# A change to a kernel

A Trainium2 kernel in Tile for eight cores. Each change is traced through the code before it is run; then its result is given, and at the end why.

## The inputs

From the reference program:

~~~python
kernel_name = 'mk_adj_resnorm_d4_adj_r2_f84c0d'
~~~

The reference program's inputs, by name, type and shape, before any split over the cores:

~~~text
x: bfloat16 [4096, 128]
adj: bfloat16 [4096, 4096]
L0_gnn_w_global: bfloat16 [1]
L0_gnn_w_local: bfloat16 [4096]
L0_gnn_W_agg: bfloat16 [128, 128]
L1_gnn_H_v: bfloat16 [128, 1]
L2_gnn_W1: bfloat16 [128, 16]
L2_gnn_W2: bfloat16 [16, 128, 128]
L2_gnn_b: bfloat16 [16, 128]
L3_gnn_W: bfloat16 [128, 128]
L3_gnn_b: bfloat16 [128]
~~~

## The kernel

This version passes the check below. Lines that stand in the diff are not repeated here, as marked.

~~~python
import concourse.bass as bass
from concourse import mybir
from concourse.masks import make_identity
AF = mybir.ActivationFunctionType
OP = mybir.AluOpType
AX = mybir.AxisListType
# ... lines 7 to 20 stand in the diff
def kernel(tc, ins, outs):
    nc = tc.nc
    pid = nc.sync.partition_id()
    with tc.sbuf_pool(name="const", bufs=1) as cp, tc.sbuf_pool(name="work", bufs=1) as wk, \
            tc.psum_pool(name="psum", bufs=1) as pp:
        with tc.manual_schedule():
            body(tc, nc, pid, ins, outs, cp, wk, pp)
def body(tc, nc, pid, ins, outs, cp, wk, pp):
    x, adj, out = ins["x"], ins["adj"], outs[0]
    act, dve, pool, pe, sp = nc.scalar, nc.vector, nc.gpsimd, nc.tensor, nc.sync
    A = cp.tile([128, 8, 4, 512], BF, name="A")
    AT = cp.tile([128, 32, 512], BF, name="AT")
    MK = cp.tile([128, 2, 32, 256], BF, name="MK")
# ... lines 34 to 50 stand in the diff
    b2 = cp.tile([16, 128], BF, name="b2")
    w3 = cp.tile([128, 128], BF, name="w3")
    hb = cp.tile([128, 128], BF, name="hb")
# ... lines 54 to 63 stand in the diff
        for h in range(2):
            eng = act if h and r == 0 else sp
            eng.dma_start(out=A[:, r, 2 * h:2 * h + 2, c0:c1], in_=ar[:, h, :, 512 * r + c0:512 * r + c1])
    def load_x(u0, u1):
# ... lines 68 to 93 stand in the diff
    sp.dma_start(out=b3[:], in_=ins["L3_gnn_b"][:].partition_broadcast(128))
    sp.dma_start(out=w2[:], in_=ins["L2_gnn_W2"].rearrange("k c f -> c k f"))
# ... lines 96 to 101 stand in the diff
    dve.memset(ZE[:, 0, 0:2], 0.0)
    dve.memset(ones[:], 1.0)
# ... lines 104 to 196 stand in the diff
            mv = wk.tile([128, n, 2], F32, name=name + "mv")
            rs = wk.tile([128, n], F32, name=name + "rs")
            nm = wk.tile([128, n], F32, name=name + "nm")
            for i, b in enumerate(bs):
                dve.bn_stats(st[:, i], y[:, b])
            for i in range(n):
                dve.bn_aggr(mv[:, i], st[:, i])
            return mv, rs, nm
        def ln_rstd(mv, rs):
            act.activation(rs[:], mv[:, :, 1], AF.Ln, bias=epst[:, 0:1])
            act.activation(rs[:], rs[:], AF.Exp, scale=-0.5)
        def ln_shift(mv, rs, nm):
            dve.scalar_tensor_tensor(nm[:], mv[:, :, 0], -1.0, rs[:], OP.mult, OP.mult)
        def ln_apply(dst, y, bs, rs, nm, engines):
            for i, b in enumerate(bs):
                e = engines[i]
                if e == "a":
                    act.activation(dst(b), y[:, b], AF.Identity, scale=rs[:, i:i + 1], bias=nm[:, i:i + 1])
# ... lines 215 to 243 stand in the diff
        x3f = x1f
        ob = wk.tile([128, 4, 128], BF, name="ob")
        y2 = wk.tile([128, 4, 128], F32, name="y2")
        y3 = y4 = y2
        rec = wk.tile([128, 4], F32, name="rec")
        nT = wk.tile([16, 512], BF, name="nT")
        x2T = wk.tile([128, 512], BF, name="x2T")
        yb = wk.tile([128, 512], BF, name="yb")
        base3 = wk.tile([128, 4, 128], F32, name="base3")
        rsum = wk.tile([128, 4], F32, name="rsum")
        okq = wk.tile([128, 2, 2], BF, name="okq")
# ... lines 255 to 293 stand in the diff
                pe.matmul(ck[:], lhsT=ones_b[:], rhs=okq[:, h, q:q + 1],
                          start=(h == 0 and q == 0), stop=(h == 1 and q == 1), skip_group_check=True)
        def residual1(h):
            for q in range(2):
# ... lines 298 to 314 stand in the diff
            nb = spreads[h, g] = bank(4 + g % 3, [128, 4, 256], BF, "nb")
            for i in range(4):
                for q in range(2):
# ... lines 318 to 395 stand in the diff
                mrow = fb.tile([128, 4], F32, name="mrow")
                dgt = fb.tile([128, 128], F32, name="dgt")
                rm = fb.tile([128, 4], F32, name="rm")
                ef = fb.tile([128, 4, 128], BF, name="ef")
                eT = fb.tile([128, 4, 128], BF, name="eT")
                xs32 = xs[:].rearrange("p u q f -> p (u q f)").bitcast(F32)
                acc = xs32[:, 0:516].rearrange("p (b f) -> p b f", b=4)
                zf = xs32[:, 516:1028].rearrange("p (b f) -> p b f", b=4)
                pen = xs32[:, 1028:1540].rearrange("p (b f) -> p b f", b=4)
                sP = bank(4, [128, 128], F32, "sP")
                tP = bank(5, [128, 4, 128], BF, "tP")
# ... lines 407 to 413 stand in the diff
                    for i in range(4):
                        dve.tensor_tensor(zf[:, i], a[:, i], sP[:], OP.mult)
                    dve.tensor_tensor(zf, zf, pen, OP.add)
                dve.memset(mrow[:], -1e38)
                dve.memset(acc, 0.0)
                with tc.For_i(0, 8, 1) as r:
                    for b in range(4):
                        true_logits(r, b)
                        dve.tensor_reduce(rm[:], zf, AX.X, OP.max)
                        dve.tensor_tensor(mrow[:], mrow[:], rm[:], OP.max)
                dve.tensor_scalar(mrow[:], mrow[:], -1.0, None, OP.mult)
                with tc.For_i(0, 8, 1) as r:
                    for b in range(4):
                        true_logits(r, b)
                        for i in range(4):
                            act.activation(ef[:, i], zf[:, i], AF.Exp, bias=mrow[:, i:i + 1])
                            pe.transpose(tP[:, i], ef[:, i], idb[:])
                        dve.tensor_copy(eT[:], tP[:])
                        xv = x1_all[:, b // 2, bass.ds(r, 1), b % 2, :].rearrange("p r f -> p (r f)")
                        for i in range(4):
                            pe.matmul(oP[i // 2][:, i % 2, 0:129], lhsT=eT[:, i], rhs=xv,
                                      start=(i % 2 == 0), stop=True, skip_group_check=True)
                        for h in range(2):
                            dve.tensor_tensor(acc[:, 2 * h:2 * h + 2], acc[:, 2 * h:2 * h + 2], oP[h][:, :, 0:129], OP.add)
                dve.tensor_scalar(mrow[:], acc[:, :, 128], 1e-30, None, OP.max)
# ... lines 439 to 449 stand in the diff
                for g in range(4):
                    spread(0, g)
                    scale_x(0, g)
# ... lines 453 to 459 stand in the diff
        acc2 = [bank(h, [128, 2, 256], F32, f"acc{h}") for h in range(2)]
        def node_bias(h):
            for q in range(2):
# ... lines 463 to 542 stand in the diff
            sp.dma_start(out=outr[h], in_=o_all[:, h])
~~~

## The check

Each version is built for the chip and then run in the instruction-level simulator with its race detector on. The run must end, and the outputs must be finite and agree with the reference within bounds. A version can fail by a data race, a semaphore race, a deadlock, NaN or inf, wrong values, a read of memory that it has not written, or a refusal by the build. The simulator fills memory that was never written with NaN and refuses most reads of bytes that still belong to an earlier tile. Tile gives a tile its slot at its first write; tiles of one tag take their slots in the order in which the code first writes them, while other ready work may be reordered; a deadlock over slots is found when the kernel is built.

## Change 1, to the kernel above

~~~diff
--- before.py
+++ after.py
@@ -7,14 +7,13 @@
 ET = mybir.EngineType
 BF = mybir.dt.bfloat16
 F32 = mybir.dt.float32
-U16 = mybir.dt.uint16
 I32 = mybir.dt.int32
 EPS = 1e-5
 RING = ("core_a", "core_b", "hbm")
 SUM_LO, SUM_HI = 0.007, 8000.0
 POOL_MUL = ((0, 1, 2), (0, 1, 2))
 DVE_MUL = ((), (3, 4))
-SPLIT_Z = (6, 7)
+SPLIT_Z = (0, 1, 2, 3, 4)
 GATHER = "R p q f -> S p R q f"
 def input_shard_spec():
     return {"adj": (RING, None), "L0_gnn_w_local": (RING,)}
@@ -34,17 +33,16 @@
     ZE = cp.tile([128, 2, 32, 256], BF, name="ZE")
     xs = cp.tile([128, 16, 2, 128], BF, name="xs")
     xo = cp.tile([128, 4, 128], BF, name="xo")
-    sc_all = cp.tile([128, 8, 4], F32, name="sc_all")
+    sc_all = cp.tile([128, 2, 8, 2], F32, name="sc_all")
     x1_all = cp.tile([128, 2, 8, 2, 129], BF, name="x1_all")
     z_all = cp.tile([128, 2, 8, 2, 129], BF, name="z_all")
     def as_rows(t):
         return t[:].rearrange("p h r q f -> p (h r q f)")[:, 0:4096].rearrange(
             "p (h r q f) -> p h r q f", h=2, r=8, q=2)
     x3_all, o_all = as_rows(x1_all), as_rows(z_all)
-    scr = ZE[:, 1].rearrange("p t i -> p (t i)")
-    scf32 = scr.bitcast(F32)
-    base = scf32[:, 0:512].rearrange("p (b f) -> p b f", b=4)
-    sB = scf32[:, 512:1024]
+    scf32 = ZE[:, 1].rearrange("p t i -> p (t i)").bitcast(F32)
+    base = scf32[:, 2048:2560].rearrange("p (b f) -> p b f", b=4)
+    sB = scf32[:, 2560:3072]
     wagg = cp.tile([128, 128], BF, name="wagg")
     w1 = cp.tile([128, 16], BF, name="w1")
     w2 = cp.tile([128, 16, 128], BF, name="w2")
@@ -54,10 +52,12 @@
     b3 = cp.tile([128, 128], BF, name="b3")
     wl = cp.tile([128, 4], BF, name="wl")
     wg = cp.tile([128, 1], BF, name="wg")
-    wlB = cp.tile([128, 512], BF, name="wlB")
     def bank(i, shape, dt, name):
         return pp.tile(shape, dt, name=name, tag=f"b{i}")
-    act.preload_act_table_set("natural_log_exp_and_others")
+    def blocks(h):
+        return (2 * h, 2 * h + 1)
+    def cols(h):
+        return slice(256 * h, 256 * h + 256)
     xr = x.rearrange("(u p q) f -> p u q f", u=16, q=2)
     ar = adj.rearrange("(h p q) j -> p h q j", h=2, q=2)
     def load_a(r, c0=0, c1=512):
@@ -68,26 +68,25 @@
         sp.dma_start(out=xs[:, u0:u1], in_=xr[:, u0:u1])
     load_a(0, 0, 256)
     load_a(0, 256, 512)
-    load_x(0, 2)
+    act.preload_act_table_set("natural_log_exp_and_others")
     load_a(1)
-    load_x(2, 4)
+    load_x(0, 4)
     sp.dma_start(out=wl[:].rearrange("p (h q) -> p h q", h=2),
                  in_=ins["L0_gnn_w_local"].rearrange("(h p q) -> p h q", h=2, q=2))
     sp.dma_start(out=wg[:], in_=ins["L0_gnn_w_global"][:].partition_broadcast(128))
-    sp.dma_start(out=wlB[:], in_=ins["L0_gnn_w_local"][:].partition_broadcast(128))
     load_a(2)
     load_x(4, 8)
     load_a(3)
     load_x(8, 12)
     load_a(4)
     load_x(12, 16)
+    load_a(5)
+    load_a(6)
+    load_a(7)
     sp.dma_start(out=xo[:].rearrange("p (h q) f -> p h q f", h=2),
                  in_=x[bass.ds(pid * 512, 512), :].rearrange("(h p q) f -> p h q f", h=2, q=2))
-    load_a(5)
     sp.dma_start(out=wagg[:], in_=ins["L0_gnn_W_agg"][:, :])
     sp.dma_start(out=hb[:], in_=ins["L1_gnn_H_v"][:, :].rearrange("f o -> (o f)").partition_broadcast(128))
-    load_a(6)
-    load_a(7)
     sp.dma_start(out=w3[:], in_=ins["L3_gnn_W"][:, :])
     sp.dma_start(out=w1[:], in_=ins["L2_gnn_W1"][:, :])
     sp.dma_start(out=b2[:], in_=ins["L2_gnn_b"][:, :])
@@ -96,6 +95,7 @@
     idb = cp.tile([128, 128], BF, name="idb")
     idf = cp.tile([128, 128], F32, name="idf")
     ones = cp.tile([128, 128], F32, name="ones")
+    ones_b = cp.tile([128, 1], BF, name="ones_b")
     epst = cp.tile([128, 1], F32, name="epst")
     x1b = wk.tile([128, 4, 129], BF, name="x1b")
     zb = wk.tile([128, 4, 129], BF, name="zb")
@@ -104,93 +104,19 @@
     dve.memset(epst[:], EPS)
     make_identity(nc, idb[:])
     make_identity(nc, idf[:])
+    pool.memset(ones_b[:], 1.0)
     pool.memset(x1b[:, :, 128:129], 1.0)
     pool.memset(zb[:, :, 128:129], 1.0)
     warm = bank(1, [128, 512], F32, "warm")
     for i in range(5):
         pe.matmul(warm[:], lhsT=ZE[:, 0, 0, 0:128], rhs=ZE[:, 0, 0:2, :].rearrange("p t i -> p (t i)"), start=True, stop=True)
-    with tc.collective(replica_groups=[list(range(8))], sems=9,
+    with tc.collective(replica_groups=[list(range(8))], sems=10,
                        shared_outs=[sc_all[:], x1_all[:], z_all[:]]) as cc:
         sems = iter(cc.sems)
         def send(dst, src, pat=GATHER):
             sem = next(sems)
             inc = cc.remote_dma_broadcast_einops(dst, src, remote_sem=sem, repeat=pat)
             return lambda: cc.wait_inc(sem, inc, acquire=[dst])
-        sg = wk.tile([128, 5], F32, name="sg")
-        s = wk.tile([128, 4], F32, name="s")
-        s2 = wk.tile([128, 4], F32, name="s2")
-        hc = wk.tile([128, 128], F32, name="hc")
-        hm = wk.tile([128, 1], F32, name="hm")
-        gb = wk.tile([128, 512], BF, name="gb")
-        w3T = wk.tile([128, 128], BF, name="w3T")
-        y = wk.tile([128, 4, 128], F32, name="y")
-        g = bank(0, [128, 512], F32, "g")
-        def transposes(u):
-            p = bank(4 + u % 4, [128, 2, 4, 128], BF, "tp")
-            for q in range(2):
-                for b in range(4):
-                    pe.transpose(p[:, q, b, :], A[:, u // 2, b, 256 * (u % 2) + q:256 * (u % 2) + 256:2], idb[:])
-            dst = AT[:, 2 * u:2 * u + 2, :].rearrange("p k (b i) -> p k b i", b=4)
-            if u < 15:
-                act.copy(dst, p[:])
-            else:
-                act.copy(dst[:, 0], p[:, 0])
-                dve.tensor_copy(dst[:, 1], p[:, 1])
-        def layer0(u):
-            for q in range(2):
-                pe.matmul(g[:], lhsT=xs[:, u, q, :], rhs=AT[:, 2 * u + q, :],
-                          start=(u == 0 and q == 0), stop=(u == 15 and q == 1))
-        def mask(r):
-            for h in range(2):
-                mk, at = MK[:, h, 4 * r:4 * r + 4], AT[:, 4 * r:4 * r + 4, 256 * h:256 * h + 256]
-                if r in POOL_MUL[h] + DVE_MUL[h]:
-                    dve.tensor_scalar(mk, at, 0.0, None, OP.not_equal)
-                else:
-                    dve.tensor_scalar(mk, at, 0.0, -1.0, OP.is_equal, OP.mult)
-        def sigmoids(step):
-            if step == 0:
-                dve.tensor_scalar(sg[:, 0:4], wl[:], -1.0, 87.0, OP.mult, OP.min)
-                dve.tensor_scalar(sg[:, 4:5], wg[:], -1.0, 87.0, OP.mult, OP.min)
-                dve.tensor_scalar(sB.rearrange("p (h q i) -> p h q i", h=2, q=2),
-                                  wlB[:].rearrange("p (h i q) -> p h q i", h=2, q=2), -1.0, 87.0, OP.mult, OP.min)
-            elif step == 1:
-                act.activation(sg[:], sg[:], AF.Exp)
-                act.activation(sB, sB, AF.Exp)
-            else:
-                dve.tensor_scalar(sg[:], sg[:], 1.0, None, OP.add)
-                dve.reciprocal(sg[:], sg[:])
-                dve.tensor_scalar(s[:], sg[:, 0:4], sg[:, 4:5], None, OP.mult)
-                dve.tensor_scalar(s2[:], s[:], -1.0, 2.0, OP.mult, OP.add)
-                dve.tensor_scalar(sB, sB, 1.0, None, OP.add)
-                dve.reciprocal(sB, sB)
-                dve.tensor_scalar(sB, sB, sg[:, 4:5], None, OP.mult)
-        for u in range(16):
-            r = u // 2
-            transposes(u)
-            if u >= 2:
-                layer0(u - 2)
-            if u % 2 == 0 and r >= 1:
-                mask(r - 1)
-            if u in (5, 7, 9):
-                sigmoids((u - 5) // 2)
-            if u == 13:
-                dve.tensor_reduce(hm[:], hb[:], AX.X, OP.add)
-                dve.tensor_scalar(hm[:], hm[:], 1.0 / 128, None, OP.mult)
-                dve.tensor_scalar(hc[:], hb[:], hm[:, 0:1], None, OP.subtract)
-                for b in range(4):
-                    pool.tensor_scalar(base[:, b], xo[:, b], s2[:, b:b + 1], 0.0, OP.mult, OP.add)
-        layer0(14)
-        layer0(15)
-        pa = [bank(1 + h, [128, 2, 128], F32, f"pa{h}") for h in range(2)]
-        for h in range(2):
-            cols = slice(256 * h, 256 * h + 256)
-            dve.tensor_tensor(gb[:, cols], g[:, cols], sB[:, cols], OP.mult)
-            for q in range(2):
-                b = 2 * h + q
-                pe.matmul(pa[h][:, q], lhsT=gb[:, b * 128:(b + 1) * 128], rhs=wagg[:],
-                          start=(q == 0), stop=True, skip_group_check=True)
-        for h in range(2):
-            dve.scalar_tensor_tensor(y[:, 2 * h:2 * h + 2], pa[h][:], 0.0, base[:, 2 * h:2 * h + 2], OP.max, OP.add)
         def ln_stats(y, bs, name):
             n = len(bs)
             st = wk.tile([128, n, 6], F32, name=name + "st")
@@ -215,29 +141,127 @@
                 else:
                     eng = dve if e == "v" else pool
                     eng.tensor_scalar(dst(b), y[:, b], rs[:, i:i + 1], nm[:, i:i + 1], OP.mult, OP.add)
+        sg = wk.tile([128, 5], F32, name="sg")
+        s = wk.tile([128, 4], F32, name="s")
+        s2 = wk.tile([128, 4], F32, name="s2")
+        hc = wk.tile([128, 128], F32, name="hc")
+        hm = wk.tile([128, 1], F32, name="hm")
+        gb = wk.tile([128, 512], BF, name="gb")
+        w3T = wk.tile([128, 128], BF, name="w3T")
+        y = wk.tile([128, 4, 128], F32, name="y")
+        g_ps = bank(0, [128, 512], F32, "g_ps")
+        def slots(u):
+            t = 16 * (u % 2) + 2 * (u // 2)
+            return slice(t, t + 2)
+        def transposes(u):
+            p = bank(4 + u % 4, [128, 2, 4, 128], BF, "tp")
+            for q in range(2):
+                for b in range(4):
+                    pe.transpose(p[:, q, b, :], A[:, u // 2, b, 256 * (u % 2) + q:256 * (u % 2) + 256:2], idb[:])
+            dst = AT[:, slots(u)].rearrange("p k (b i) -> p k b i", b=4)
+            if u < 15:
+                act.copy(dst, p[:])
+            else:
+                act.copy(dst[:, 0], p[:, 0])
+                dve.tensor_copy(dst[:, 1], p[:, 1])
+        def layer0(u):
+            for q in range(2):
+                pe.matmul(g_ps[:], lhsT=xs[:, u, q, :], rhs=AT[:, slots(u)][:, q, :],
+                          start=(u == 0 and q == 0), stop=(u == 15 and q == 1))
+        def mask(u):
+            grp = slots(u).start // 4
+            for h in range(2):
+                mk, at = MK[:, h, slots(u)], AT[:, slots(u), cols(h)]
+                if grp in POOL_MUL[h] + DVE_MUL[h]:
+                    dve.tensor_scalar(mk, at, 0.0, None, OP.not_equal)
+                else:
+                    dve.tensor_scalar(mk, at, 0.0, -1.0, OP.is_equal, OP.mult)
+        for u in range(16):
+            transposes(u)
+            if u >= 2:
+                layer0(u - 2)
+            if 2 <= u <= 14:
+                mask(u - 2)
+            if u == 5:
+                dve.tensor_scalar(sg[:, 0:4], wl[:], -1.0, 87.0, OP.mult, OP.min)
+                dve.tensor_scalar(sg[:, 4:5], wg[:], -1.0, 87.0, OP.mult, OP.min)
+            if u == 7:
+                act.activation(sg[:], sg[:], AF.Exp)
+            if u == 8:
+                dve.tensor_scalar(sg[:], sg[:], 1.0, None, OP.add)
+                dve.reciprocal(sg[:], sg[:])
+                dve.tensor_scalar(s[:], sg[:, 0:4], sg[:, 4:5], None, OP.mult)
+                dve.tensor_scalar(s2[:], s[:], -1.0, 2.0, OP.mult, OP.add)
+            if u == 10:
+                ps = bank(1, [128, 512], F32, "ps")
+                for b in range(4):
+                    pe.transpose(ps[:, 128 * b:128 * b + 128], s[:, b:b + 1].to_broadcast([128, 128]), idf[:])
+            if u == 11:
+                act.copy(sB, ps[:])
+        for b in range(4):
+            pool.tensor_scalar(base[:, b], xo[:, b], s2[:, b:b + 1], 0.0, OP.mult, OP.add)
+        dve.tensor_reduce(hm[:], hb[:], AX.X, OP.add)
+        dve.tensor_scalar(hm[:], hm[:], 1.0 / 128, None, OP.mult)
+        dve.tensor_scalar(hc[:], hb[:], hm[:, 0:1], None, OP.subtract)
+        layer0(14)
+        layer0(15)
         x1f = wk.tile([128, 4, 128], F32, name="x1f")
         sco = wk.tile([128, 4], F32, name="sco")
         junk = wk.tile([128, 4, 128], BF, name="junk")
         sraw = wk.tile([128, 4], F32, name="sraw")
-        ball = (0, 1, 2, 3)
-        mv0, rs0, nm0 = ln_stats(y, ball, "l0")
-        ln_rstd(mv0, rs0)
-        for b in range(4):
-            dve.tensor_tensor_reduce(junk[:, b], y[:, b], hc[:], 1.0, 0.0, OP.mult, OP.add, sraw[:, b:b + 1])
-        dve.tensor_tensor(sco[:], sraw[:], rs0[:], OP.mult)
-        w_sc = send(sc_all[:], sco[:], "R p b -> S p R b")
-        ln_shift(mv0, rs0, nm0)
-        ln_apply(lambda b: x1b[:, b, 0:128], y, ball, rs0, nm0, "vava")
-        w_x1 = [send(x1_all[:, h], x1b[:, 2 * h:2 * h + 2]) for h in range(2)]
-        mask(7)
-        for i, b in enumerate(ball):
-            pool.tensor_scalar(x1f[:, b], y[:, b], rs0[:, i:i + 1], nm0[:, i:i + 1], OP.mult, OP.add)
-        w_sc()
+        pa = [bank(1 + h, [128, 2, 128], F32, f"pa{h}") for h in range(2)]
+        scf = sc_all[:].rearrange("p h r q -> p (h r q)")
+        def gate(h):
+            dve.tensor_tensor(gb[:, cols(h)], g_ps[:, cols(h)], sB[:, cols(h)], OP.mult)
+            for q in range(2):
+                b = 2 * h + q
+                pe.matmul(pa[h][:, q], lhsT=gb[:, b * 128:(b + 1) * 128], rhs=wagg[:],
+                          start=(q == 0), stop=True, skip_group_check=True)
+        def stats0(h):
+            dve.scalar_tensor_tensor(y[:, 2 * h:2 * h + 2], pa[h][:], 0.0, base[:, 2 * h:2 * h + 2], OP.max, OP.add)
+            return ln_stats(y, blocks(h), f"l0{h}")
+        def scores(h, mv, rs):
+            ln_rstd(mv, rs)
+            for b in blocks(h):
+                dve.tensor_tensor_reduce(junk[:, b], y[:, b], hc[:], 1.0, 0.0, OP.mult, OP.add, sraw[:, b:b + 1])
+            dve.tensor_tensor(sco[:, 2 * h:2 * h + 2], sraw[:, 2 * h:2 * h + 2], rs[:], OP.mult)
+            return send(sc_all[:, h], sco[:, 2 * h:2 * h + 2], "R p q -> S p R q")
+        def rows1(h, mv, rs, nm):
+            ln_shift(mv, rs, nm)
+            ln_apply(lambda b: x1b[:, b, 0:128], y, blocks(h), rs, nm, "va")
+            return send(x1_all[:, h], x1b[:, 2 * h:2 * h + 2])
+        def logits(h, g):
+            for t in range(4 * g, 4 * g + 4):
+                at = AT[:, t].rearrange("p (h i) -> p h i", h=2)
+                if g in SPLIT_Z:
+                    dve.tensor_scalar(ZE[:, h, t], at[:, h], scf[:, t:t + 1], 60.0, OP.mult, OP.min)
+                elif h == 0:
+                    dve.tensor_scalar(ZE[:, :, t], at, scf[:, t:t + 1], 60.0, OP.mult, OP.min)
+        def exps(h, g):
+            ze = ZE[:, h, 4 * g:4 * g + 4]
+            act.activation(ze, ze, AF.Exp)
+        def mul_mask(eng, h, g):
+            ze = ZE[:, h, 4 * g:4 * g + 4]
+            eng.tensor_tensor(ze, ze, MK[:, h, 4 * g:4 * g + 4], OP.mult)
+        gate(0)
+        gate(1)
+        ln0 = stats0(0)
+        w_sc = [scores(0, *ln0[:2])]
+        w_x1 = [rows1(0, *ln0)]
+        ln1 = stats0(1)
+        w_sc[0]()
+        w_sc.append(scores(1, *ln1[:2]))
+        logits(0, 0)
+        exps(0, 0)
+        w_x1.append(rows1(1, *ln1))
+        w_sc[1]()
         for w in w_x1:
             w()
         tw = bank(3, [128, 128], BF, "tw")
         pe.transpose(tw[:], w3[:], idb[:])
         act.copy(w3T[:], tw[:])
+        for h, ln in enumerate((ln0, ln1)):
+            ln_apply(lambda b: x1f[:, b], y, blocks(h), ln[1], ln[2], "pp")
         x2b = wk.tile([128, 4, 128], BF, name="x2b")
         x2f = wk.tile([128, 4, 128], F32, name="x2f")
         x3b = wk.tile([128, 4, 128], BF, name="x3b")
@@ -255,39 +279,23 @@
         oki = wk.tile([1, 1], I32, name="oki")
         u_sb = wk.tile([128, 4, 4, 256], BF, name="u_sb")
         node = wk.tile([128, 2, 16], BF, name="node")
-        scf = sc_all[:].rearrange("p r b -> p (r b)")
+        x1v = x1_all[:].rearrange("p h r q f -> p (h r q) f")
+        zv = z_all[:].rearrange("p h r q f -> p (h r q) f")
+        x3v = x3_all.rearrange("p h r q f -> p (h r q) f")
         num = [bank(h, [128, 2, 256], F32, f"num{h}") for h in range(2)]
-        def logits(h, r):
-            for t in range(4 * r, 4 * r + 4):
-                at = AT[:, t].rearrange("p (h i) -> p h i", h=2)
-                if r in SPLIT_Z:
-                    dve.tensor_scalar(ZE[:, h, t], at[:, h], scf[:, t:t + 1], 60.0, OP.mult, OP.min)
-                elif h == 0:
-                    dve.tensor_scalar(ZE[:, :, t], at, scf[:, t:t + 1], 60.0, OP.mult, OP.min)
-        def exps(h, r):
-            ze = ZE[:, h, 4 * r:4 * r + 4]
-            act.activation(ze, ze, AF.Exp)
-        def mul_mask(eng, h, r):
-            ze = ZE[:, h, 4 * r:4 * r + 4]
-            eng.tensor_tensor(ze, ze, MK[:, h, 4 * r:4 * r + 4], OP.mult)
         started = set()
-        def attend(src, h, rs_, stop=False):
-            for r in rs_:
-                for b in range(4):
+        def attend(src, h, gs, stop=False):
+            for g in gs:
+                for t in range(4 * g, 4 * g + 4):
                     for q in range(2):
-                        pe.matmul(num[h][:, q, 0:129], lhsT=src[:, h, 4 * r + b, 128 * q:128 * q + 128],
-                                  rhs=x1_all[:, b // 2, r, b % 2, :],
-                                  start=(h not in started), stop=(stop and r == rs_[-1] and b == 3), skip_group_check=True)
+                        pe.matmul(num[h][:, q, 0:129], lhsT=src[:, h, t, 128 * q:128 * q + 128], rhs=x1v[:, t, :],
+                                  start=(h not in started), stop=(stop and g == gs[-1] and t % 4 == 3), skip_group_check=True)
                         started.add(h)
-        def half(h):
-            return (2 * h, 2 * h + 1), slice(256 * h, 256 * h + 256)
-        ones_b = wk.tile([128, 1], BF, name="ones_b")
-        pool.memset(ones_b[:], 1.0)
         def row_sums(h):
             rc, sm = rec[:, 2 * h:2 * h + 2], num[h][:, :, 128]
             dve.tensor_scalar(rc, sm, 1e-30, None, OP.max)
+            dve.tensor_scalar(okq[:, h], sm, SUM_LO, None, OP.is_ge)
             dve.reciprocal(rc, rc)
-            dve.tensor_scalar(okq[:, h], sm, SUM_LO, None, OP.is_ge)
             dve.scalar_tensor_tensor(okq[:, h], sm, SUM_HI, okq[:, h], OP.is_le, OP.mult)
         def count_ok(h):
             for q in range(2):
@@ -298,17 +306,15 @@
                 b = 2 * h + q
                 dve.scalar_tensor_tensor(y2[:, b], num[h][:, q, 0:128], rec[:, b:b + 1], x1f[:, b], OP.mult, OP.add)
         def x2_t(h):
-            _, cols = half(h)
             tp = bank(3, [128, 256], BF, "tp2")
             for q in range(2):
                 pe.transpose(tp[:, q * 128:(q + 1) * 128], x2b[:, 2 * h + q], idb[:])
-            dve.tensor_copy(x2T[:, cols], tp[:])
+            dve.tensor_copy(x2T[:, cols(h)], tp[:])
         def nodes(h):
-            _, cols = half(h)
             nd = bank(3, [128, 2, 16], F32, "nd")
             for q in range(2):
-                pe.matmul(nd[:, q], lhsT=x2T[:, 256 * h + 128 * q:256 * h + 128 * q + 128], rhs=w1[:],
-                          start=(q == 0), stop=True, skip_group_check=True)
+                c = 256 * h + 128 * q
+                pe.matmul(nd[:, q], lhsT=x2T[:, c:c + 128], rhs=w1[:], start=(q == 0), stop=True, skip_group_check=True)
             dve.tensor_copy(node[:], nd[:])
         spreads = {}
         def spread(h, g):
@@ -318,78 +324,83 @@
                     pe.transpose(nb[:, i, q * 128:(q + 1) * 128],
                                  node[:, q, 4 * g + i:4 * g + i + 1].to_broadcast([128, 128]), idb[:])
         def scale_x(h, g):
-            _, cols = half(h)
-            dve.tensor_tensor(u_sb[:, g], spreads[h, g][:], x2T[:, cols].unsqueeze(1).to_broadcast([128, 4, 256]), OP.mult)
+            dve.tensor_tensor(u_sb[:, g], spreads[h, g][:], x2T[:, cols(h)].unsqueeze(1).to_broadcast([128, 4, 256]), OP.mult)
         def contract(h, g, zp):
             for i in range(4):
                 for q in range(2):
                     pe.matmul(zp[:, q], lhsT=u_sb[:, g, i, q * 128:(q + 1) * 128], rhs=w2[:, 4 * g + i],
                               start=(g == 0 and i == 0 and q == 0), stop=(g == 3 and i == 3), skip_group_check=True)
         def node_n(h):
-            _, cols = half(h)
             np_ = bank(3, [16, 256], F32, "np")
-            pe.matmul(np_[:], lhsT=w1[:], rhs=x2T[:, cols], start=True, stop=True)
-            act.copy(nT[:, cols], np_[:])
-        for r in range(8):
-            if r >= 3:
-                attend(MK, 0, [r])
-        for r in range(8):
-            logits(0, r)
-            exps(0, r)
-        for r in POOL_MUL[0]:
-            mul_mask(pool, 0, r)
-        attend(ZE, 0, [3, 0, 4, 5, 1, 6, 2, 7], stop=True)
+            pe.matmul(np_[:], lhsT=w1[:], rhs=x2T[:, cols(h)], start=True, stop=True)
+            act.copy(nT[:, cols(h)], np_[:])
+        attend(MK, 0, [3])
+        for g in range(1, 8):
+            logits(0, g)
+            exps(0, g)
+            if g == 1:
+                mask(13)
+            if g == 2:
+                mask(14)
+            if g == 3:
+                mask(15)
+        for g in POOL_MUL[0]:
+            mul_mask(pool, 0, g)
+        attend(ZE, 0, [3])
+        attend(MK, 0, [4, 5, 6, 7])
+        attend(ZE, 0, [0, 4, 1, 5, 6, 2, 7], stop=True)
+        for g in range(3):
+            logits(1, g)
         ck = bank(2, [1, 1], F32, "ck")
         row_sums(0)
+        residual1(0)
+        ln0 = ln_stats(y2, blocks(0), "l10")
+        attend(MK, 1, [5, 6, 7])
         count_ok(0)
-        residual1(0)
-        mv, rs, nm = ln_stats(y2, (0, 1), "l10")
-        attend(MK, 1, [5, 6, 7])
-        for r in (0, 1, 2):
-            logits(1, r)
-            exps(1, r)
-        ln_rstd(mv, rs)
-        ln_shift(mv, rs, nm)
-        ln_apply(lambda b: x2b[:, b], y2, (0, 1), rs, nm, "vv")
-        for r in (3, 4, 5, 6, 7):
-            logits(1, r)
-            exps(1, r)
-        for r in POOL_MUL[1]:
-            mul_mask(pool, 1, r)
-        ln_apply(lambda b: x2f[:, b], y2, (0, 1), rs, nm, "pp")
+        logits(1, 3)
+        for g in (0, 1, 5):
+            exps(1, g)
+        ln_rstd(*ln0[:2])
+        ln_shift(*ln0)
+        ln_apply(lambda b: x2b[:, b], y2, blocks(0), *ln0[1:], "vv")
+        logits(1, 4)
+        for g in (3, 4, 2, 6, 7):
+            exps(1, g)
+        for g in POOL_MUL[1]:
+            mul_mask(pool, 1, g)
+        ln_apply(lambda b: x2f[:, b], y2, blocks(0), *ln0[1:], "pp")
+        attend(ZE, 1, [5])
         x2_t(0)
         attend(ZE, 1, [0])
         nodes(0)
         mul_mask(dve, 1, 3)
+        spread(0, 0)
         attend(ZE, 1, [3])
-        spread(0, 0)
         spread(0, 1)
         mul_mask(dve, 1, 4)
-        attend(ZE, 1, [1, 4])
         scale_x(0, 0)
+        attend(ZE, 1, [4, 1])
         spread(0, 2)
+        scale_x(0, 1)
+        scale_x(0, 2)
+        attend(ZE, 1, [6, 2, 7], stop=True)
         spread(0, 3)
-        scale_x(0, 1)
-        attend(ZE, 1, [5])
         zp0 = bank(7, [128, 2, 128], F32, "zp0")
-        contract(0, 0, zp0)
-        attend(ZE, 1, [6, 2, 7], stop=True)
+        for g in range(3):
+            contract(0, g, zp0)
         row_sums(1)
+        residual1(1)
+        ln1 = ln_stats(y2, blocks(1), "l11")
         count_ok(1)
-        residual1(1)
-        mv1, rs1, nm1 = ln_stats(y2, (2, 3), "l11")
+        scale_x(0, 3)
         dve.tensor_scalar(oki[:], ck[:], 511.5, None, OP.is_ge)
-        ln_rstd(mv1, rs1)
-        contract(0, 1, zp0)
-        scale_x(0, 2)
-        ln_shift(mv1, rs1, nm1)
-        ln_apply(lambda b: x2b[:, b], y2, (2, 3), rs1, nm1, "va")
-        scale_x(0, 3)
-        contract(0, 2, zp0)
         contract(0, 3, zp0)
+        ln_rstd(*ln1[:2])
+        ln_shift(*ln1)
+        ln_apply(lambda b: x2b[:, b], y2, blocks(1), *ln1[1:], "va")
         node_n(0)
         dve.tensor_copy(zb[:, 0:2, 0:128], zp0[:])
-        ln_apply(lambda b: x2f[:, b], y2, (2, 3), rs1, nm1, "pp")
+        ln_apply(lambda b: x2f[:, b], y2, blocks(1), *ln1[1:], "pp")
         ok = nc.values_load(oki[0:1, 0:1], engines=[ET.PE, ET.Activation, ET.DVE, ET.Pool, ET.SP], min_val=0, max_val=1)
         with tc.If(ok < 1):
             with tc.sbuf_pool(name="fb", bufs=1) as fb:
@@ -407,7 +418,7 @@
                 oP = [bank(6 + h, [128, 2, 256], F32, f"oP{h}") for h in range(2)]
                 A6 = A[:].rearrange("p r b (h c q) -> p r b h c q", h=2, q=2)
                 def true_logits(r, b):
-                    dve.tensor_scalar(dgt[:], idf[:], sc_all[:, bass.ds(r, 1), b], None, OP.mult)
+                    dve.tensor_scalar(dgt[:], idf[:], sc_all[:, b // 2, bass.ds(r, 1), b % 2], None, OP.mult)
                     pe.matmul(sP[:], lhsT=ones[:], rhs=dgt[:], start=True, stop=True)
                     a = A6[:, bass.ds(r, 1), :, b // 2, :, b % 2].rearrange("p r b c -> p (r b) c")
                     dve.tensor_scalar(pen, a, 0.0, -3e38, OP.is_equal, OP.mult)
@@ -439,11 +450,11 @@
                 dve.reciprocal(mrow[:], mrow[:])
                 for i in range(4):
                     dve.scalar_tensor_tensor(y2[:, i], acc[:, i, 0:128], mrow[:, i:i + 1], x1f[:, i], OP.mult, OP.add)
-                mvf, rsf, nmf = ln_stats(y2, ball, "fb")
-                ln_rstd(mvf, rsf)
-                ln_shift(mvf, rsf, nmf)
-                ln_apply(lambda b: x2b[:, b], y2, ball, rsf, nmf, "vvvv")
-                ln_apply(lambda b: x2f[:, b], y2, ball, rsf, nmf, "vvvv")
+                lnf = ln_stats(y2, (0, 1, 2, 3), "fb")
+                ln_rstd(*lnf[:2])
+                ln_shift(*lnf)
+                ln_apply(lambda b: x2b[:, b], y2, (0, 1, 2, 3), *lnf[1:], "vvvv")
+                ln_apply(lambda b: x2f[:, b], y2, (0, 1, 2, 3), *lnf[1:], "vvvv")
                 x2_t(0)
                 nodes(0)
                 zpf = bank(7, [128, 2, 128], F32, "zpf")
@@ -453,7 +464,7 @@
                     contract(0, g, zpf)
                 node_n(0)
                 dve.tensor_copy(zb[:, 0:2, 0:128], zpf[:])
-        wz0 = send(z_all[:, 0], zb[:, 0:2])
+        w_z = [send(z_all[:, 0], zb[:, 0:2])]
         x2_t(1)
         nodes(1)
         zp1 = bank(2, [128, 2, 128], F32, "zp1")
@@ -463,80 +474,71 @@
                 b = 2 * h + q
                 pe.matmul(acc2[h][:, q, 0:128], lhsT=nT[:, b * 128:(b + 1) * 128], rhs=b2[:],
                           start=(q == 0), stop=False, skip_group_check=True)
-        def spmm2(jh, ih, rs_):
-            for r in rs_:
-                for qj in range(2):
-                    t = 4 * r + 2 * jh + qj
-                    for q in range(2):
-                        b = 2 * ih + q
-                        pe.matmul(acc2[ih][:, q, 0:129], lhsT=AT[:, t, b * 128:(b + 1) * 128],
-                                  rhs=z_all[:, jh, r, qj, :], start=False,
-                                  stop=(jh == 1 and r == 7 and qj == 1), skip_group_check=True)
-        wz0()
+        def spmm2(ih, ts):
+            for t in ts:
+                for q in range(2):
+                    b = 2 * ih + q
+                    pe.matmul(acc2[ih][:, q, 0:129], lhsT=AT[:, t, b * 128:(b + 1) * 128], rhs=zv[:, t, :],
+                              start=False, stop=(t == 31), skip_group_check=True)
+        w_z[0]()
         for g in range(4):
             spread(1, g)
             if g >= 2:
                 scale_x(1, g - 2)
         scale_x(1, 2)
         scale_x(1, 3)
+        node_bias(0)
         contract(1, 0, zp1)
         contract(1, 1, zp1)
         node_n(1)
         contract(1, 2, zp1)
         contract(1, 3, zp1)
         dve.tensor_copy(zb[:, 2:4, 0:128], zp1[:])
-        wz1 = send(z_all[:, 1], zb[:, 2:4])
-        wz1()
-        node_bias(0)
+        w_z.append(send(z_all[:, 1], zb[:, 2:4]))
+        w_z[1]()
         node_bias(1)
-        spmm2(0, 0, range(8))
-        spmm2(0, 1, range(8))
-        spmm2(1, 0, range(8))
-        spmm2(1, 1, range(8))
+        spmm2(0, range(16))
+        spmm2(1, range(16))
+        spmm2(0, range(16, 32))
+        spmm2(1, range(16, 32))
         w_x3 = []
         for h in range(2):
-            bs = (2 * h, 2 * h + 1)
             dve.scalar_tensor_tensor(y3[:, 2 * h:2 * h + 2], acc2[h][:, :, 0:128], 0.0,
                                      x2f[:, 2 * h:2 * h + 2], OP.max, OP.add)
-            mv, rs, nm = ln_stats(y3, bs, f"l2{h}")
-            ln_rstd(mv, rs)
-            ln_shift(mv, rs, nm)
-            ln_apply(lambda b: x3b[:, b], y3, bs, rs, nm, "va")
+            ln = ln_stats(y3, blocks(h), f"l2{h}")
+            ln_rstd(*ln[:2])
+            ln_shift(*ln)
+            ln_apply(lambda b: x3b[:, b], y3, blocks(h), *ln[1:], "va")
             w_x3.append(send(x3_all[:, h], x3b[:, 2 * h:2 * h + 2]))
             dve.tensor_copy(rsum[:, 2 * h:2 * h + 2], acc2[h][:, :, 128])
-            ln_apply(lambda b: x3f[:, b], y3, bs, rs, nm, "pp")
+            ln_apply(lambda b: x3f[:, b], y3, blocks(h), *ln[1:], "pp")
         for w in w_x3:
             w()
-        for b in ball:
+        for b in range(4):
             dve.scalar_tensor_tensor(base3[:, b], b3[:], rsum[:, b:b + 1], x3f[:, b], OP.mult, OP.add)
         g3 = [bank(4 + h, [128, 256], F32, f"g3{h}") for h in range(2)]
-        def spmm3(jh, ih):
-            for r in range(8):
-                for qj in range(2):
-                    t = 4 * r + 2 * jh + qj
-                    pe.matmul(g3[ih][:], lhsT=x3_all[:, jh, r, qj, :], rhs=AT[:, t, 256 * ih:256 * ih + 256],
-                              start=(jh == 0 and r == 0 and qj == 0), stop=(jh == 1 and r == 7 and qj == 1))
-        spmm3(0, 0)
-        spmm3(0, 1)
-        spmm3(1, 0)
+        def spmm3(ih, ts):
+            for t in ts:
+                pe.matmul(g3[ih][:], lhsT=x3v[:, t, :], rhs=AT[:, t, cols(ih)], start=(t == 0), stop=(t == 31))
+        spmm3(0, range(16))
+        spmm3(1, range(16))
+        spmm3(0, range(16, 32))
         outr = out.rearrange("(r h p q) f -> h p r q f", r=8, h=2, q=2)
         w_o = []
         for h in range(2):
-            bs = (2 * h, 2 * h + 1)
-            cols = slice(256 * h, 256 * h + 256)
-            dve.tensor_copy(yb[:, cols], g3[h][:])
+            dve.tensor_copy(yb[:, cols(h)], g3[h][:])
             if h == 0:
-                spmm3(1, 1)
+                spmm3(1, range(16, 32))
             p4 = bank(6 + h, [128, 2, 128], F32, f"p4{h}")
             for q in range(2):
                 b = 2 * h + q
                 pe.matmul(p4[:, q], lhsT=yb[:, b * 128:(b + 1) * 128], rhs=w3T[:],
                           start=(q == 0), stop=True, skip_group_check=True)
             dve.tensor_tensor(y4[:, 2 * h:2 * h + 2], p4[:], base3[:, 2 * h:2 * h + 2], OP.add)
-            mv, rs, nm = ln_stats(y4, bs, f"l3{h}")
-            ln_rstd(mv, rs)
-            ln_shift(mv, rs, nm)
-            ln_apply(lambda b: ob[:, b], y4, bs, rs, nm, "va")
+            ln = ln_stats(y4, blocks(h), f"l3{h}")
+            ln_rstd(*ln[:2])
+            ln_shift(*ln)
+            ln_apply(lambda b: ob[:, b], y4, blocks(h), *ln[1:], "va")
             w_o.append(send(o_all[:, h], ob[:, 2 * h:2 * h + 2]))
         for h in range(2):
             w_o[h]()
~~~

### Trace

1. Hunks in order, without judgement.
 - Header: `U16` goes; `SPLIT_Z` becomes `(0, 1, 2, 3, 4)`.
 - Const tiles: `sc_all` becomes `[128, 2, 8, 2]`; `base` and `sB` move to fp32 columns 2048:2560 and 2560:3072 of `ZE[:, 1]`.
 - `wlB` goes; helpers `blocks` and `cols` come.
 - Loads: the table preload, `load_x` and `load_a` calls are reordered.
 - `ones_b` moves to `cp`; `sems=9` becomes 10.
 - Layer 0: `slots(u)` reorders `AT` and `MK` by (h, r, q); masks go per `u`; `sB` comes from PE transposes into `ps` (tag b1).
 - Layer 0 norm: per half, with two `sc_all` sends, and `logits(0, 0)` between them.
 - Attention: groups `g` of four `t`; `mask(13)`, `mask(14)`, `mask(15)` move into the logits loop; matmul order changes.
 - Fallback: new score indexing, `lnf`.
 - Layers 2 and 3: `zv`, `x3v` views, with `t` loops of 0–15 and 16–31.

2. Names. Do any uses of removed names survive? `ball`, `half`, `scr`, `wlB` and `g` as a bank are replaced in the hunks by `(0, 1, 2, 3)`, `blocks`/`cols`, the inline `scf32`, the transposes and `g_ps`. `U16` appears in no printed line. `ln0` and `ln1` are three-tuples, so `*ln0[:2]`, `*ln0` and `*ln0[1:]` match `ln_rstd(mv, rs)`, `ln_shift(mv, rs, nm)` and the tail of `ln_apply`. Nothing fails to resolve.

3. Slot map. `t = 16 * (u % 2) + 2 * (u // 2)`: u=0 gives 0:2, u=1 gives 16:18, u=12 gives 12:14, u=13 gives 28:30, u=14 gives 14:16, u=15 gives 30:32. Shard r is split into two column halves h = u % 2, so t = 16h + 2r + q. The views `"p h r q f -> p (h r q) f"` and `scf` flatten to the same order. `layer0` uses `AT[:, slots(u)][:, q, :]` with `xs[:, u, q, :]`, so node rows still match.

4. `sB`. `s[:, b:b + 1].to_broadcast([128, 128])` transposed by fp32 `idf` fills `ps[:, 128*b : ...]` with s along the free axis, in fp32 as the transpose's input dtype. Four blocks fill one 2 KiB bank. `act.copy(sB, ps[:])` evacuates it at u=11, before `pa[0]`, the next tag-b1 tile, is written. `warm`, the earlier b1 tile, has only PE writers before `ps`. The sigmoid product is the same as the former `sB`, now ordered by block, which is how `AT` columns `(b i)` run.

5. Aliasing. fp32 column 2048 is bf16 element 4096, so t = 16: `base` covers t 16–19 (group 4) and `sB` t 20–23 (group 5) of `ZE[:, 1]`. Does a logit overwrite them early? `logits(0, g)` writes both halves only for g outside `SPLIT_Z`, so 5, 6, 7. `logits(0, 5)` comes after `gate(1)`, the last reader of `sB`. Group 4 of half 1 is written by `logits(1, 4)`, after `stats0(1)` read `base`. The early `logits(0, 0)` writes only `ZE[:, 0, 0:4]`. The warmup reads `ZE[:, 0, 0:2]`, which `dve.memset(ZE[:, 0, 0:2], 0.0)` writes.

6. Semaphores. Sends: scores 2, x1 2, z 2, x3 2, o 2, ten in all against `sems=10`. `logits(0, 0)` reads `scf` columns 0–3, within `sc_all[:, 0]`, after `w_sc[0]()`. Groups 4–7 read columns 16–31 after `w_sc[1]()`. Both x1 halves are waited for by `for w in w_x1: w()` before the first `attend`. The counts agree.

7. Masks: who writes each `MK` slot before it is read? In the u loop, `if 2 <= u <= 14: mask(u - 2)` gives mask(0) at u=2, mask(5) at u=7, and mask(12) last, at u=14. Thus mask(13), mask(14) and mask(15) are left over. They stand in the later loop:
 `if g == 1: mask(13)`, `if g == 2: mask(14)`, `if g == 3: mask(15)`.
 By step 3 they write t 28:30, 14:16 and 30:32.

8. First mask reader: `attend(MK, 0, [3])`, placed just before `for g in range(1, 8):`. Its inner loop is `for t in range(4 * g, 4 * g + 4)` with g=3, so t = 12, 13, 14, 15. t=12 and 13 come from mask(12). t=14 and 15 come only from mask(14), which the code writes after this call, on the third and later lines of a loop not yet begun. So `lhsT=src[:, h, t, 128 * q:128 * q + 128]` for t=14, q=0 reads `MK[:, 0, 14, 0:128]`, written by nobody yet.

9. Could something else have filled those bytes? `MK` is its own `cp` tile with `bufs=1`. The memsets name `ZE`, `ones`, `epst`, `ones_b`, `x1b`, `zb`, not `MK`; its only writer is `mask`. Could dependency tracking put mask(14) first? Dependencies follow the traced order: a read traced before the write makes the write wait for the read. The matmul therefore precedes mask(14) on every schedule, so this is not a race but an ordered read of unwritten memory. Group 3 of half 0 is not in `POOL_MUL[0]`, so the direct `MK` matmul is truly part of the algorithm.

10. What follows: those bytes hold the NaN fill, which, if the read went through, would enter `num[0]` for both q, including column 128, the row sum. `okq` comparisons with NaN would presumably give 0 and lead to `tc.If(ok < 1)`, where half 0 is recomputed from `A` and the sums. That fallback could even repair the final numbers, but it comes after the unwritten read.

11. Remaining readers. `attend(MK, 0, [4, 5, 6, 7])` needs t 16–31, the last from mask(13) and mask(15); both are traced before it. `attend(MK, 1, [5, 6, 7])` is also later. `mul_mask(dve, 1, 3)` uses `MK[:, 1, 12:16]` after mask(14). `mul_mask(dve, 1, 4)` needs t 16–19 from u=1 and 3. Only the first `attend` is early.

12. ZE readers. `attend(ZE, 0, [3])` follows `exps(0, 3)`. Half 1: `logits(1, 0..4)` precede their exps, while groups 5–7 are written by `logits(0, 5..7)`. Groups 0–2 are multiplied by pool before their matmuls. All are covered.

13. PSUM groups. `num[0]` starts with one `start` flag at q=0; the Trainium skill's PSUM page says a `first_mm` clears bits over the whole bank and quadrants, so q=1 then overwrites clear columns. `spmm2` goes through t 0–15 then 16–31 with `start=False` after `node_bias`; `spmm3` starts at t=0 and stops at 31. These close.

14. Weighing. One fault is certain on every schedule: `attend(MK, 0, [3])` reads `MK[:, 0, 14:16]` before `mask(14)`. It is met before the softmax sums exist. The simulator may report it as an uninitialised read or as the NaN it yields; the cause is a read of never-written memory, so that is forecast, with NaN as the near alternative.

Verdict before the run: it reads memory that it has not written, or goes out of bounds (chance of passing: 4 in 100).

### Result

The version read memory that it had not written, or went out of bounds.

~~~text
concourse.bass_interp.WorkerFailure: Worker process crashed during simulation: 1 (exit code 1), 2 (exit code 1), 3 (exit code 1), 4 (exit code 1), 5 (exit code 1), 6 (exit code 1), 7 (exit code 1), 8 (exit code 1)
Worker 1 raised RuntimeError: Attempt to read data for sbuf tensor MK_109 (id: 8) accessed memory that's uninitialized
(The other workers' errors are in this exception's `raised`, and on stderr.)
~~~

## Trying a fix

Step 8 found it: the message's MK_109 is `MK`, which `attend(MK, 0, [3])` reads at t=14 and 15 before `mask(14)` writes them. The call must follow the loop; step 11 clears the other readers, so they stay.

~~~diff
--- before.py
+++ after.py
@@ -335,5 +335,4 @@
             pe.matmul(np_[:], lhsT=w1[:], rhs=x2T[:, cols(h)], start=True, stop=True)
             act.copy(nT[:, cols(h)], np_[:])
-        attend(MK, 0, [3])
         for g in range(1, 8):
             logits(0, g)
@@ -347,4 +346,5 @@
         for g in POOL_MUL[0]:
             mul_mask(pool, 0, g)
+        attend(MK, 0, [3])
         attend(ZE, 0, [3])
         attend(MK, 0, [4, 5, 6, 7])
~~~

After the loop, mask(12) and mask(14) have written t 12 to 15, so the read is ordered behind both. The loop holds no TensorE work, so the TensorE order and the first `start` on `num[0]` stay as they were; no tile, bank or send count changes. What remains is a second fault, hidden so far because the run stopped early: in the later norms, the reordered groups or the sends. The recount of groups and banks shows none. Chance of passing: 88 in 100.

The patched version passed the check.

The run confirms the cure: `mask(14)` now comes ahead of the matmuls that need it. It was not run on a chip. "The call must follow the loop" is too strong: it need only follow `mask(14)`, and moving that mask ahead of the `attend` is another place to mend. The patch keeps the whole change and the TensorE order; it gives up only the early start of the group 3 matmuls.

## Why change 1 failed

A read that is traced before the only write to its bytes finds memory that nothing has filled. The rule comes from the check as stated and from the run's message; the missing write comes from the code. In the kernel before the change, `mask(7)` came before every `attend(MK, ...)`.

A chip would be harmed too: leftover bytes would enter `num[0]`, row sum included. The `SUM_LO`/`SUM_HI` guard catches only sums out of range. Not run.

The trace in hindsight. The forecast was right. Steps 7 and 8 decided it; the first run settles step 9's ordering question and step 14's choice between an unwritten read and the NaN it would yield, and the patched version's pass fits step 11's clearing of the other readers. Five small false statements touch nothing decisive. Step 1: "two `sc_all` sends, and `logits(0, 0)` between them"; `logits(0, 0)` follows `w_sc.append(scores(1, *ln1[:2]))`, so it stands after both sends and before `w_sc[1]()`. Step 2: "`U16` appears in no printed line"; the removed line `U16 = mybir.dt.uint16` prints it. Step 9: "The memsets name `ZE`, `ones`, `epst`, `ones_b`, `x1b`, `zb`"; the fallback also has `dve.memset(mrow[:], -1e38)` and `dve.memset(acc, 0.0)`, neither touching `MK`. Step 4: "now ordered by block"; the removed `sB` was written through `"p (h q i) -> p h q i"` and already ran by block. Step 10: "half 0 is recomputed from `A` and the sums"; the fallback rebuilds `y2` for all four blocks, from `A`, `sc_all`, `x1_all` and `x1f`, and takes its sums anew from `acc`. Step 10's "presumably" about comparisons with NaN, and its repair by the fallback, are guesses that stay not run, since the failing version stopped at the read.

To carry over. When a change makes a producer's granularity finer or moves its last calls into a later loop, list which slots each call fills under the new index map and check that every reader, at the place where it is traced, stays within the slots already filled.
